# A change to a kernel

A Trainium2 kernel in raw Bass. Each change is traced through the code before it is run; then its result is given, and at the end why.

## The inputs

From the reference program:

~~~python
kernel_name = 'mk_gnn_preln_d2_gnn_r8_1206c7'
~~~

The reference program's inputs, by name, type and shape:

~~~text
x: float32 [12500, 256]
src: int32 [200000]
dst: int32 [200000]
edge_attr_16: float32 [200000, 16]
edge_attr_4: float32 [200000, 4]
L0_gnn_W_up0: float32 [64, 64]
L0_gnn_W_up1: float32 [64, 64]
L0_gnn_M1: float32 [16, 64]
L0_gnn_M2: float32 [64, 64]
L0_gnn_M3: float32 [64, 64]
L0_gnn_M4: float32 [64, 256]
L0_gnn_W_lin0: float32 [64, 64]
L0_gnn_W_lin1: float32 [64, 64]
L0_gnn_Wsc0: float32 [64, 64]
L0_gnn_Wsc1: float32 [64, 64]
L0_gnn_Wc0: float32 [64, 5]
L0_gnn_Wc1: float32 [64, 4]
L0_gnn_WB0: float32 [64, 64]
L0_gnn_WB1: float32 [64, 64]
L0_gnn_gamma0: float32 [64]
L0_gnn_beta0: float32 [64]
L0_gnn_gamma1: float32 [64]
L1_gnn_W1: float32 [256, 256]
L1_gnn_al1: float32 [4, 64]
L1_gnn_ar1: float32 [4, 64]
L1_gnn_b1: float32 [256]
L1_gnn_W2: float32 [256, 256]
L1_gnn_al2: float32 [4, 64]
L1_gnn_ar2: float32 [4, 64]
L1_gnn_b2: float32 [256]
~~~

## The kernel

This version passes the check below. Parts that the changes do not touch are left out, as marked.

~~~python
from contextlib import ExitStack
import numpy as np
import concourse.bass as bass
from concourse import mybir
F32, I32, BF16 = mybir.dt.float32, mybir.dt.int32, mybir.dt.bfloat16
ALU, ACT = mybir.AluOpType, mybir.ActivationFunctionType
X = mybir.AxisListType.X
P = 128
N, E, C, H, HID, R = 12500, 200000, 64, 4, 64, 16
D = 4 * C
NT = -(-N // P)
NP_ = NT * P
NPAIR = NT // 2
NQUAD = -(-NT // 4)
VALID = N - (NT - 1) * P
HALF = 4 * P
SBT = 32
SB = -(-E // (SBT * P))
T = SB * SBT
EP = T * P
TG = 14
TP = T // TG
CH = EP // P
# ... lines 24 to 30 stand in the diff
SPARE = 4
BIG = 1.0e30
SKIP = float(1 << 22)
EPS = 1e-5
assert FILLED > 0 and 0 < LAST <= SBT and EC <= EP and NT % 2 == 0 and T == TG * TP and EP == P * CH and T % 8 == 0 and SB % 2 == 1
class Signal:
    def __init__(self, sem, per=1, inc=1, ahead=0):
        self.sem, self.per, self.inc, self.base = sem, per, inc, ahead * per * inc
    def at(self, i, k=None, back=0):
        k = (self.per if k is None else k) - back * self.per
        return i * (self.per * self.inc) + (self.base + k * self.inc)
class Count:
    def __init__(self, sem):
        self.sem, self.n = sem, 0
# ... lines 45 to 48 left out
def bc(ap, dim, shape):
    return ap.unsqueeze(dim).to_broadcast(shape)
def col(ap, n):
    return bass.IndirectOffsetOnAxis(ap=ap[:, n:n + 1], axis=0)
# ... lines 53 to 58 left out
def program(nc, a, out):
    q = Shared()
    q.a, q.out, q.sems = a, out, []
    top = ExitStack()
    with top:
# ... lines 64 to 67 left out
        def sb(ctx, name, shape, dt=F32):
            return ctx.enter_context(nc.sbuf_tensor(unique(name), shape, dt))
        def pb(ctx, name, shape, dt=F32):
            return ctx.enter_context(nc.psum_tensor(unique(name), shape, dt))
        def sem(name):
            q.sems.append(nc.alloc_semaphore(name=unique(name)))
            return q.sems[-1]
        def dram(name, shape, dt=F32):
            return nc.dram_tensor(name, shape, dt, kind="Internal").ap()
        q.sb, q.pb, q.sem = sb, pb, sem
# ... lines 78 to 88 left out
        q.behind_d = dram("behind", (1 + P * P,))
        q.iota_f = sb(top, "iota_f", [P, P])
        q.ident = sb(top, "ident", [P, P])
        q.seg_add, q.seg_back, q.seg_mul = (sb(top, "seg_" + n, [P, SB * H * (SBT + 1)], BF16) for n in ("add", "back", "mul"))
        q.samep = sb(top, "samep", [P, CH])
        q.chunk_node, q.chunk_at, q.chunk_head, q.chunk_fix = (sb(top, "chunk_" + n, [P, 1], I32) for n in ("node", "at", "head", "fix"))
        q.chunk_link = sb(top, "chunk_link", [P, H])
        q.chunk_whole = sb(top, "chunk_whole", [H, P])
        q.head_idx = sb(top, "head_idx", [TP, TG], I32)
        q.fix_idx = sb(top, "fix_idx", [TP, TG], I32)
        q.row_idx = sb(top, "row_idx", [P, P], I32)
        q.first_idx = sb(top, "first_idx", [P, P], I32)
        q.unit = sb(top, "unit", [P, 2 * H])
        q.eps_c = sb(top, "eps_c", [P, 1])
        q.stat = sb(top, "stat", [P, 4])
        q.wl = sb(top, "wl", [P, 2, C])
        q.wbd, q.wsd = (sb(top, n, [P, 2, P]) for n in ("wbd", "wsd"))
        q.wc, q.gmm = sb(top, "wc", [P, 9]), sb(top, "gmm", [P, 3])
# ... lines 107 to 130 left out
def head(nc, q):
    a, sb, pb = q.a, q.sb, q.pb
    line = a["dst_line"]
    B, XB, EB = 3, 5, 4
    LAG = 6
    with ExitStack() as c:
        ii = sb(c, "ii", [P, P], I32)
        d, dp = sb(c, "d", [TP, TG, P], I32), sb(c, "dp", [TP, TG, 2], I32)
        same, pos, lp = (sb(c, n, [TP, TG, P]) for n in ("same", "pos", "lp"))
# ... lines 140 to 154 left out
        ps = [pb(c, f"ps_s{k}", [P, 4, P]) for k in range(2)]
        hist, pre = pb(c, "hist", [P, P]), pb(c, "pre", [P, 1])
        pT = [pb(c, f"pT{b}", [P, 2, 2 * P]) for b in range(2)]
        pU = [pb(c, f"pU{b}", [P, 2, D]) for b in range(2)]
# ... lines 159 to 168 left out
        own = Count(q.sem("hd_pool"))
        made = {"lay": []}
        lay = [(src, dst, g0) for src, dst in ((lp, q.lastpos), (same, q.whole)) for g0 in range(0, TG, 4)]
# ... lines 172 to 174 left out
        with nc.Block(no_gpsimd_drain=True) as block:
            @block.vector
            def _(eng):
                def flags():
                    n = dv.up(eng.memset(same[:, :, P - 1:P], 0.0))
                    eng.wait_ge(s_d, 32)
                    n = dv.up(eng.tensor_tensor(same[:, :, 0:P - 1], d[:, :, 0:P - 1], d[:, :, 1:P], ALU.is_equal))
# ... lines 182 to 190 left out
                    made["pos"] = dv.up(eng.tensor_scalar(pos[:, :, :], same[:, :, :], -1.0, 1.0, ALU.mult, ALU.add))
                    eng.wait_ge(dv.sem, k)
                    for j, v in enumerate((hi, lo)):
                        made["oh"] = dv.up(eng.tensor_tensor(oh[:, j, :, :], bc(v[:, :], 2, [TP, TG, P]),
                                                             bc(q.iota_f[:TP, :], 1, [TP, TG, P]), ALU.is_equal))
                    eng.wait_ge(dv.sem, made["pos"])
                    n = dv.up(eng.tensor_tensor(pos[:, :, :], pos[:, :, :], bc(q.iota_f[:TP, :], 1, [TP, TG, P]), ALU.mult))
                    eng.wait_ge(dv.sem, n)
                    made["lp"] = dv.up(eng.tensor_tensor_scan(flat(lp), flat(same), flat(pos), 0.0, ALU.mult, ALU.add))
                def counts():
# ... lines 201 to 210 left out
                    made["whole"] = dv.up(eng.tensor_copy(same[:, :, :], bc(wh[:, :], 2, [TP, TG, P])))
# ... lines 212 to 251 left out
                def before(i):
                    here = slice(2 * i, 2 * i + 2)
# ... lines 254 to 258 left out
                    n = dv.up(eng.tensor_tensor(le[:, i % 2, :, :], ends[i % EB][:, :, :], bc(q.node_id[:, here], 2, [P, 2, P]), ALU.is_le))
# ... lines 260 to 272 left out
                for i in range(NPAIR):
# ... lines 274 to 282 left out
                    for j in range(compared(i - 1), compared(i)):
                        before(j)
                eng.wait_ge(dv.sem, made["lay"][-1])
            @block.gpsimd
            def _(eng):
                eng.iota(ii[:, :], pattern=[[1, P]], base=0, channel_multiplier=0).then_inc(s_io, 1)
                n = own.up(eng.memset(q.ident[:, :], 0.0))
                eng.wait_ge(own.sem, n)
                eng.affine_select(out=q.ident[:, :], in_=q.ident[:, :], compare_op=ALU.not_equal, fill=1.0, base=0,
                                  pattern=[[-1, P]], channel_multiplier=1).then_inc(s_id, 1)
                n = own.up(eng.memset(q.upper[:, :], 1.0))
                eng.wait_ge(own.sem, n)
                eng.affine_select(out=q.upper[:, :], in_=q.upper[:, :], compare_op=ALU.is_gt, fill=0.0, base=0,
                                  pattern=[[1, P]], channel_multiplier=-1).then_inc(s_up, 1)
                eng.iota(fi_i[:, :], pattern=[[TP * P, TG]], base=0, channel_multiplier=P).then_inc(s_fi, 1)
                eng.iota(q.chunk_at[:, :], pattern=[[1, 1]], base=-1, channel_multiplier=CE)
                eng.iota(q.node_id[:, :], pattern=[[P, P]], base=0, channel_multiplier=1).then_inc(s_nid, 1)
# ... lines 300 to 302 left out
                for i in range(NPAIR):
                    if i >= EB:
                        eng.wait_ge(s_le, i - EB + 1)
                    for k in range(2):
                        eng.indirect_dma_start(out=ends[i % EB][:, k, :], out_offset=None, in_=a["dst_rows"],
                                               in_offset=col(q.cut_idx, 2 * i + k)).then_inc(s_end[i % EB], 16)
# ... lines 309 to 346 left out
            def _(eng):
# ... lines 348 to 358 left out
                def laid(n):
                    src, dst, g0 = lay[n]
                    eng.wait_ge(dv.sem, max(made["lp"] if src is lp else made["whole"], made["lay"][n - 2] if n > 1 else 0))
# ... lines 362 to 391 left out
            def _(eng):
# ... lines 393 to 397 left out
                for i in range(NPAIR + 1):
# ... lines 399 to 408 left out
                    if i > 0:
# ... lines 410 to 413 left out
                        eng.activation(up[p % B][:, :, :], pU[p % 2][:, :, :], ACT.Copy).then_inc(s_row, 1)
def layer0_edges(nc, q):
    a, sb, pb = q.a, q.sb, q.pb
    B = 4
    K = 2 * B
    BOTH = 3
    with ExitStack() as c:
# ... lines 421 to 423 left out
        at = sb(c, "at", [4 * R, 2, HALF])
        sh = sb(c, "sh", [P, B, 8, 4])
        gb = sb(c, "gb", [P, B, 8, 5, C])
# ... lines 427 to 439 left out
        s_at = [Signal(q.sem(f"at{m}"), inc=16, ahead=1) for m in range(2)]
        s_sh = [Signal(q.sem(f"sh{g}"), inc=16) for g in range(B)]
        s_g = [Signal(q.sem(f"g{k}"), per=4, inc=16) for k in range(K)]
        s_mm = Signal(q.sem("mm"), per=6)
        s_si = Signal(q.sem("si"), per=6)
        s_mm.base = s_si.base = 4
        s_pt = Signal(q.sem("pt"), per=K)
        s_ts = Signal(q.sem("ts"), per=K)
        s_sq = Signal(q.sem("sq"), per=K)
        s_sel = Signal(q.sem("sel"), per=K, ahead=1)
        s_use = Signal(q.sem("use"), per=K, ahead=1)
        s_msg = Signal(q.sem("msg"), per=K, ahead=1)
        s_sum = Signal(q.sem("sum"), per=K, ahead=1)
        s_ev = Signal(q.sem("ev"), per=K, ahead=1)
        s_st = [Signal(q.sem(f"st{k}"), per=2, inc=16, ahead=1) for k in range(4)]
        dv = Signal(q.sem("dv"), per=4 * K, ahead=1)
# ... lines 456 to 466 left out
        with nc.Block() as block:
            @block.sync
            def _(eng):
                for s in s_st:
                    eng.sem_inc(s.sem, s.base)
# ... lines 472 to 475 left out
                def body(i, last):
                    for k in range(1, K + 1):
                        eng.wait_ge(s_ev.sem, s_ev.at(i, k - 1))
                        eng.nop(nofuse=True)
                        eng.dma_start(out_v[i * K + (k - 1), :, :, :], ost[:, (k - 1) % 4, :, :]).then_inc(s_st[(k - 1) % 4].sem, 16)
                        if k in (4, 8) and not last:
                            eng.wait_ge(s_mm.sem, s_mm.at(i, radial[k]))
                            eng.nop(nofuse=True)
                            features(i + 2, k // 4 - 1)
                        if k % 2 == 0 and not last:
                            eng.wait_ge(s_msg.sem, s_msg.at(i, k))
                            eng.nop(nofuse=True)
                            harmonics(i + 1, group(k))
# ... lines 489 to 499 left out
                for m, done in ((0, 1), (1, 4)):
                    eng.wait_ge(s_mm.sem, done)
                    features(1, m)
                over(eng, body)
                eng.wait_ge(s_ev.sem, s_ev.at(SB - 1, K))
                eng.dma_start(out_v[SB * K, :, :, :], ost[:, K % 4, :, :]).then_inc(s_st[K % 4].sem, 16)
                eng.wait_ge(s_st[0].sem, s_st[0].at(SB - 1) + 16)
                for s in s_st[1:]:
                    eng.wait_ge(s.sem, s.at(SB - 1))
                for m in range(2):
                    eng.wait_ge(s_at[m].sem, 16 * (SB + 1))
            @block.gpsimd
            def _(eng):
                def body(i, last):
                    for k in range(1, K + 1):
                        eng.wait_ge(s_use.sem, s_use.at(i, k, back=1))
                        eng.nop(nofuse=True)
                        for j in range(filled(last, k)):
                            eng.indirect_dma_start(out=gb[:, group(k), half(k) + j, 0:4, :].rearrange("p a c -> p (a c)"), out_offset=None,
                                                   in_=q.table0[:, :],
                                                   in_offset=bass.IndirectOffsetOnAxis(ap=q.src[:, (i * K + k - 1) * 4 + j:(i * K + k - 1) * 4 + j + 1], axis=0)).then_inc(s_g[k - 1].sem, 16)
# ... lines 521 to 523 left out
            def _(eng):
                eng.sem_inc(s_sum.sem, s_sum.base - 1)
# ... lines 526 to 539 left out
                def sums(i, k):
# ... lines 541 to 547 left out
                    ins.then_inc(s_sum.sem, 1)
# ... lines 549 to 558 left out
                def body(i, last):
                    for k in range(1, K + 1):
                        if not (last and k == K):
                            eng.wait_ge(s_use.sem, s_use.at(i, k - 1))
                            if k in (4, 8):
                                eng.wait_ge(s_si.sem, s_si.at(i, radial[k] - 1))
                            eng.nop(nofuse=True)
                            paths(k + 1)
                        sums(i, k - 1)
                        if k in radial and not (last and k > 2):
                            eng.wait_ge(s_si.sem, s_si.at(i, radial[k] - 1))
                            if k in (4, 8):
                                m = k // 4 - 1
                                eng.wait_ge(s_at[m].sem, s_at[m].at(i, 1))
                                eng.nop(nofuse=True)
                                first_layer(m)
                            else:
                                eng.nop(nofuse=True)
                                next_layer((k - 1) % 4)
# ... lines 578 to 580 left out
            def _(eng):
                eng.sem_inc(s_ev.sem, s_ev.base - 1)
                eng.sem_inc(s_sel.sem, s_sel.base)
# ... lines 584 to 591 left out
                def choose(i, k):
                    eng.wait_ge(s_sq.sem, s_sq.at(i, k))
                    eng.wait_ge(s_sum.sem, s_sum.at(i, k - 4))
# ... lines 595 to 601 left out
                def evac(i, k):
                    eng.wait_ge(s_sum.sem, s_sum.at(i, k))
                    eng.wait_ge(s_st[k % 4].sem, s_st[k % 4].at(i, k // 4))
                    eng.activation(ost[:, k % 4, :, :], po[:, :, :], ACT.Copy).then_inc(s_ev.sem, 1)
# ... lines 606 to 612 left out
                def body(i, last):
                    for k in range(1, K + 1):
                        if not (last and k == K):
                            if k % 2 == 0:
                                eng.wait_ge(s_sh[group(k + 1)].sem, s_sh[group(k + 1)].at(i + k // K))
                            scaled(i, k + 1)
                        choose(i, k)
                        if not (last and k == K):
                            squares(i, k + 1)
                        evac(i, k - 1)
                        if k in radial and not (last and k > 2):
                            eng.wait_ge(s_mm.sem, s_mm.at(i, radial[k]))
                            silu({0: r[0][:, :, :], 1: r[1][:, :, :], 2: r3[:, 1 - pair(k), :, :]}[k % 4])
# ... lines 626 to 628 left out
            def _(eng):
                eng.sem_inc(s_use.sem, s_use.base - 1)
                eng.memset(m1[:, :], 0.0)
                eng.memset(m23[:, :, :], 0.0).then_inc(s_wz, 1)
                eng.sem_inc(dv.sem, dv.base - 3)
# ... lines 634 to 637 left out
                eng.sem_inc(s_msg.sem, s_msg.base - 1)
                eng.wait_ge(s_w, 160)
                eng.tensor_scalar(m4[:, 3 * C:D], m4[:, 3 * C:D], float(np.float32(1.0) / np.sqrt(np.float32(3.0))), None, ALU.mult).then_inc(s_m4, 1)
# ... lines 641 to 646 left out
                def dot_products(i, k, last):
                    rows, factors = tiles(k)
                    n = filled(last, k)
                    if n > 0:
                        eng.wait_ge(s_g[k - 1].sem, s_g[k - 1].at(i, n))
# ... lines 652 to 659 left out
                def body(i, last):
                    for k in range(1, K + 1):
                        b, n = k % 4, 4 * (k - 1)
                        ahead = not (last and k == K)
                        j, up = (k + 1, 0) if k < K else (1, 1)
                        rows, factors = tiles(k)
                        x0, x1 = rows[:, :, 0, :], rows[:, :, 1:4, :]
                        s1 = bc(factors[:, :, 1:4], 3, [P, 4, 3, C])
                        w = pt[k % 2][:, :, :].rearrange("p t (a c) -> p t a c", c=C)
                        both = parts[:, b:b + 5:4, :, 0, :].rearrange("p s t c -> p t s c")
                        eng.wait_ge(s_ts.sem, s_ts.at(i, k))
                        eng.tensor_tensor(w[:, :, 1, :], x0, w[:, :, 1, :], ALU.mult).then_inc(dv.sem, 1)
                        total(i, k - 1)
                        eng.wait_ge(s_sum.sem, s_sum.at(i, k - 4))
                        eng.wait_ge(dv.sem, dv.at(i, n + 1))
                        eng.tensor_tensor(msg[:, b, :, 1:4, :], bc(w[:, :, 1, :], 2, [P, 4, 3, C]), s1, ALU.mult)
                        if ahead:
                            dot_products(i + up, j, last).then_inc(dv.sem, 1)
                        eng.tensor_tensor(tmp[:, b, :, 1:4, :], x1, bc(w[:, :, 2, :], 2, [P, 4, 3, C]), ALU.mult)
                        if ahead:
                            eng.wait_ge(dv.sem, dv.at(i, n + 2))
                            dot_first(j).then_inc(dv.sem, 1)
                        eng.wait_ge(dv.sem, dv.at(i, n))
                        eng.tensor_tensor(both, rows[:, :, 0::4, :], w[:, :, 0::3, :], ALU.mult).then_inc(s_use.sem, 1)
                        if ahead:
                            eng.wait_ge(dv.sem, dv.at(i, n + 3))
                            dot_second(j).then_inc(dv.sem, 1)
# ... lines 687 to 693 left out
def stitch(nc, q):
    a, sb, pb = q.a, q.sb, q.pb
    CK, W = T // 4, SBT + 1
    with ExitStack() as c:
# ... lines 698 to 701 left out
        cum, cut, cnt, beg, non = (sb(c, n, [P, P]) for n in ("cum_e", "cut_e", "cnt_e", "beg_e", "non_e"))
        tr = pb(c, "tr", [P, 3, 512])[:, :, 0:P]
        lead = sb(c, "lead", [P, CE])
        first, base, after = (sb(c, n, [P, 1]) for n in ("first", "base", "after"))
# ... lines 706 to 722 left out
        with nc.Block(no_gpsimd_drain=True) as block:
# ... lines 724 to 745 left out
            def _(eng):
# ... lines 747 to 749 left out
                def segments(n):
                    if n == 0:
# ... lines 752 to 758 left out
                        eng.tensor_tensor(q.samep[:, 0:CE], c0[:, :], c1[:, :], ALU.is_equal).then_inc(s_seg, 1)
# ... lines 760 to 766 left out
                    elif n == 4:
                        eng.tensor_copy(base[:, :], q.chunk_at[:, :])
                        eng.tensor_scalar(after[:, :], q.samep[:, 0:1], -SKIP, SKIP, ALU.mult, ALU.add)
                        eng.tensor_tensor_scan(lead[:, 1:], q.samep[:, 1:CE], q.samep[:, 1:CE], 1.0, ALU.mult, ALU.mult).then_inc(s_seg, 1)
                    elif n == 5:
                        eng.wait_ge(s_seg, 2)
                        eng.tensor_tensor(q.chunk_link[:, :], q.samep[:, 0:1].to_broadcast([P, H]), lead[:, CE - 1:CE].to_broadcast([P, H]), ALU.mult)
                        eng.tensor_reduce(first[:, :], lead[:, :], X, ALU.add).then_inc(s_seg, 1)
# ... lines 775 to 808 left out
                def carried(x, j):
                    ts = slice(x * CK, (x + 1) * CK)
# ... lines 811 to 814 left out
                    first = 0.0 if x == 0 else cb[:, j, x * CK:x * CK + 1]
# ... lines 816 to 819 left out
                def joined(x, gs):
                    src = ps[(len(pairs) + x) % 2][:TP, :, :]
                    rows = hd[:, gs[0]:gs[-1] + 1, 0:D]
# ... lines 823 to 825 left out
                    eng.tensor_tensor(rows, rows, src.rearrange("p (g j) c -> p g (j c)", j=2), ALU.add).then_inc(s_fin, 1)
# ... lines 827 to 840 left out
            def _(eng):
# ... lines 842 to 851 left out
                def back(x, gs):
# ... lines 853 to 870 left out
            def _(eng):
                def tails_across(x, gs):
                    eng.wait_ge(s_in, x + 1)
                    eng.activation(tT[:, :, across(gs)].rearrange("p j (g t) -> p g j t", t=TP),
                                   ps[x % 2][:, :, 0:TP].rearrange("p (g j) t -> p g j t", j=2), ACT.Copy).then_inc(s_tev, 1)
# ... lines 876 to 882 left out
            def _(eng):
                for g in range(TG):
                    eng.indirect_dma_start(out=hd[:, g, :], out_offset=None, in_=q.sums0_x, element_offset=q.spare,
                                           in_offset=col(q.head_idx, g)).then_inc(s_hd, 16)
# ... lines 887 to 892 left out
def chunk_stitch(nc, q, name):
    sb, pb = q.sb, q.pb
    with ExitStack() as c:
# ... lines 896 to 905 left out
        s_tl, s_hd, s_fix, s_max, s_cm, s_cmT, s_fac, s_exp, s_row, s_dif = (
            q.sem(f"{name}_{n}") for n in ("tl", "hd", "fix", "max", "cm", "cmT", "fac", "exp", "row", "dif"))
# ... lines 908 to 912 left out
        with nc.Block(no_gpsimd_drain=True) as block:
# ... lines 914 to 917 left out
            def _(eng):
                eng.indirect_dma_start(out=hd[:, :], out_offset=None, in_=q.sums1_x, in_offset=col(q.chunk_head, 0)).then_inc(s_hd, 16)
# ... lines 920 to 924 left out
            def _(eng):
# ... lines 926 to 948 left out
                eng.tensor_tensor(by_head(tl[:, 0:D]), by_head(tl[:, 0:D]), bc(rows4[:, AL, :], 2, [P, H, C]), ALU.mult).then_inc(s_tl2, 1)
# ... lines 950 to 991 left out
            def _(eng):
# ... lines 993 to 999 left out
                eng.activation(tT[:, :, :], pt[:, D:2 * D].rearrange("p (j e) -> p j e", j=2), ACT.Copy).then_inc(s_tev, 1)
def tiles_of(g):
    return range(4 * g, min(4 * g + 4, NT))
def layer0_update(nc, q):
    a, sb, pb = q.a, q.sb, q.pb
    RB = 3
    with ExitStack() as c:
# ... lines 1007 to 1009 left out
        rows = q.x
# ... lines 1011 to 1023 left out
        s_row, s_hs = ([q.sem(f"up_{n}{b}") for b in range(RB)] for n in ("row", "hs"))
# ... lines 1025 to 1030 left out
        with nc.Block() as block:
            @block.sync
            def _(eng):
                def load(g):
                    w = width(g)
                    for k in range(2):
                        n0 = 4 * g * P + k * w
                        for h in range(2):
                            eng.dma_start(hs[g % RB][half(k), h::2, 0:w], q.hT_d[half(h), :, n0:n0 + w]).then_inc(s_hs[g % RB], 16)
# ... lines 1040 to 1056 left out
            def _(eng):
                for g in range(NQUAD):
                    if g >= RB:
                        eng.wait_ge(s_pG, g - RB + 1)
                    for x, t in enumerate(tiles_of(g)):
                        eng.indirect_dma_start(out=rows[g % RB][:, x, :], out_offset=None, in_=q.sums0_x, element_offset=q.spare,
                                               in_offset=col(q.row_idx, t)).then_inc(s_row[g % RB], 16)
            @block.vector
            def _(eng):
# ... lines 1066 to 1103 left out
                def scores(k):
# ... lines 1105 to 1108 left out
                    for j, y in enumerate((pp, rr)):
                        eng.tensor_reduce(q.we[:, j, D + k * H:D + (k + 1) * H], y[:, :].rearrange("p (h c) -> p h c", c=C), X, ALU.add).then_inc(s_we, 1)
# ... lines 1111 to 1178 left out
            def _(eng):
                def across(g):
# ... lines 1181 to 1184 left out
                    eng.activation(gT[g % 2][:, :, 0:n], pG[:, :, 0:n], ACT.Copy).then_inc(s_gT, 1)
# ... lines 1186 to 1192 left out
                def results(g):
# ... lines 1194 to 1202 left out
                    eng.activation(q.oT[:, g, :, 0:w], pO[:, :, 0:w], ACT.Copy).then_inc(s_o, 1)
# ... lines 1204 to 1213 left out
def layer0_norm_and_gat_nodes(nc, q):
    a, sb, pb = q.a, q.sb, q.pb
    B = 3
    with ExitStack() as c:
# ... lines 1218 to 1235 left out
        with nc.Block(no_gpsimd_drain=True) as block:
# ... lines 1237 to 1268 left out
            def _(eng):
# ... lines 1270 to 1295 left out
                def results(g):
# ... lines 1297 to 1303 left out
                    eng.tensor_tensor(f[g % 2][:, 0:m, :], pF[:, 0:m, 0:GR], bc(bias[:, :], 1, [P, m, GR]), ALU.add).then_inc(s_f, 1)
# ... lines 1305 to 1310 left out
            def _(eng):
                def back(g):
# ... lines 1313 to 1335 left out
                for g in range(NQUAD + 2):
                    if g < NQUAD:
                        back(g)
# ... lines 1339 to 1343 left out
            def _(eng):
                def normed(g):
# ... lines 1346 to 1348 left out
                    eng.activation(o[:, 1:4, :], o[:, 1:4, :], ACT.Copy, scale=q.stat[:, 2:3]).then_inc(s_n, 1)
# ... lines 1350 to 1366 left out
def gat_output(nc, q, n):
    a, sb, pb = q.a, q.sb, q.pb
    B, F = 4, 3
    with ExitStack() as c:
        rows = [sb(c, f"rows{b}", [P, 4, GR]) for b in range(B)]
        v = [sb(c, f"v{b}", [P, 4, D]) for b in range(B)]
        XB = n
        ex = [pb(c, f"ex{b}", [P, 4, D]) for b in range(XB)]
# ... lines 1375 to 1379 left out
        moved = lambda g, m: 16 * sum(size(y) for y in range(g % m, g + 1, m))
        times = lambda g, m: g // m + 1
        if n == 1:
# ... lines 1383 to 1388 left out
            pZ = pb(c, "pZ", [P, 2, 4 * P])
            pF = pb(c, "pF", [P, 4, 512])
            s_w, s_we, s_pZ, s_h, s_pF, s_f = (q.sem(f"o{n}_" + y) for y in ("w", "we", "pZ", "h", "pF", "f"))
            s_tab, s_sc = ([q.sem(f"o{n}_{y}{b}") for b in range(F)] for y in ("tab", "sc"))
        else:
            rd = pb(c, "rd", [P, 2, 4, H])
            x1 = [sb(c, f"x1{b}", [P, 4, D]) for b in range(B)]
            s_x1, s_out = ([q.sem(f"o{n}_{y}{b}") for b in range(B)] for y in ("x1", "out"))
        with nc.Block(no_gpsimd_drain=n == 1) as block:
            @block.sync
            def _(eng):
                if n == 1:
                    eng.dma_start(bias[:, 0:D], a["L1_gnn_b2"].partition_broadcast(P)).then_inc(s_w, 16)
                    eng.dma_start(we[:, :, 0:D], a["L1_gnn_W2"].rearrange("(j p) c -> p j c", p=P)).then_inc(s_w, 16)
                    for k, y in enumerate(("al", "ar")):
# ... lines 1404 to 1421 left out
            def _(eng):
                def gather(g):
                    if g >= B:
                        eng.wait_ge(s_v, g - B + 1)
                    for i, t in enumerate(tiles_of(g)):
                        eng.indirect_dma_start(out=rows[g % B][:, i, :], out_offset=None, in_=q.sums1_x,
                                               in_offset=col(q.row_idx, t)).then_inc(s_row[g % B], 16)
                def scatter(g):
                    eng.wait_ge(s_f, g + 1)
                    for i, t in enumerate(tiles_of(g)):
                        eng.indirect_dma_start(out=q.er_start, out_offset=col(q.first_idx, t), in_=f[g % F][:, i, FR:GR],
# ... lines 1433 to 1446 left out
            def _(eng):
                def scaled(g):
                    m, r, o = size(g), rows[g % B], v[g % B]
# ... lines 1450 to 1459 left out
                    eng.tensor_tensor(o[:, 0:m, :].rearrange("p t (h c) -> p t h c", c=C), r[:, 0:m, 0:D].rearrange("p t (h c) -> p t h c", c=C),
                                      bc(w, 3, [P, m, H, C]), ALU.mult).then_inc(s_v, 1)
                def elu(g):
# ... lines 1463 to 1466 left out
                    else:
# ... lines 1468 to 1470 left out
                        eng.tensor_tensor(o[:, 0:m, 0:C], e[:, 0:m, 0:C], x1[g % B][:, 0:m, 0:C], ALU.add)
                        u, y = (z[:, 0:m, C:D].rearrange("p t (c x) -> p t c x", x=3) for z in (o, e))
                        eng.tensor_tensor(u, y, x1[g % B][:, 0:m, C:D].rearrange("p t (x c) -> p t c x", c=C), ALU.add).then_inc(s_u, 1)
                if n == 1:
                    eng.memset(bias[:, D:], 0.0)
                    eng.wait_ge(s_w, 64)
                    for k in range(2):
                        m = dv.up(eng.tensor_tensor(wt[:, :, :], we[:, :, 0:D], bc(alr[:, k, :], 1, [P, 2, D]), ALU.mult))
                        eng.wait_ge(dv.sem, m)
                        eng.tensor_reduce(we[:, :, D + k * H:D + (k + 1) * H],
                                          wt[:, :, :].rearrange("p j (h c) -> p j h c", c=C), X, ALU.add).then_inc(s_we, 1)
                        eng.wait_ge(s_we, k + 1)
                def results(g):
# ... lines 1484 to 1488 left out
                    eng.tensor_tensor(f[g % F][:, 0:m, :], pF[:, 0:m, 0:GR], bc(bias[:, :], 1, [P, m, GR]), ALU.add).then_inc(s_f, 1)
# ... lines 1490 to 1498 left out
            def _(eng):
# ... lines 1500 to 1507 left out
                def across(g):
# ... lines 1509 to 1512 left out
                    eng.activation(hT[g % 2][:, :, 0:m], pZ[:, :, 0:m], ACT.Copy).then_inc(s_h, 1)
# ... lines 1514 to 1518 left out
            if n == 1:
                @block.tensor
                def _(eng):
# ... lines 1522 to 1529 left out
                    def features(g):
                        eng.wait_ge(s_h, g + 1)
                        if g > 0:
                            eng.wait_ge(s_f, g)
                        for i in range(size(g)):
                            for j in range(2):
                                ins = eng.matmul(pF[:, i, 0:GR], hT[g % 2][:, j, i * P:(i + 1) * P], we[:, j, :], start=j == 0, stop=j == 1)
                        ins.then_inc(s_pF, 1)
                    eng.wait_ge(s_we, 2)
                    for g in range(NQUAD + 1):
                        if g > 0:
                            features(g - 1)
                        if g < NQUAD:
# ... lines 1543 to 1549 stand in the diff
    with ExitStack() as c:
        held = sb(c, f"held{n}", [P, H, CE])
        ini = sb(c, f"ini{n}", [P, H])
        ix = sb(c, f"ix_g{n}", [P, CE], I32)
        gb = sb(c, f"gb_g{n}", [P, B, SBT, GR])
# ... lines 1555 to 1564 stand in the diff
        s_g = [Signal(q.sem(nm(f"g{p}")), per=SBT, inc=16) for p in range(B)]
        s_ge = [q.sem(nm(f"ge{x}")) for x in range(len(ENDS))]
        s_d = Signal(q.sem(nm("d")))
# ... lines 1568 to 1581 stand in the diff
        with nc.Block(no_gpsimd_drain=True) as block:
            @block.sync
            def _(eng):
                def body(s, p):
                    eng.wait_ge(s_seg.sem, s_seg.at(s))
                    eng.wait_ge(s_sum.sem, s_sum.at(s))
# ... lines 1588 to 1595 stand in the diff
                for x, ts in enumerate((slice(0, SBT), slice(SBT, CE))):
                    eng.dma_start(ix[:, ts], a["src_chunks"][:, ts]).then_inc(s_ix[x], 16)
                eng.dma_start(ch, q.er_start[0:EC, :].rearrange("(p e) h -> p (e h)", p=P)).then_inc(s_ch, 16)
                eng.dma_start(q.sums1_x[EC:, 0:D], a[f"L1_gnn_b{n}"].unsqueeze(0).to_broadcast([EP + 1 - EC, D])).then_inc(s_none, 16)
                eng.dma_start(q.sums1_x[EC:EP, D:GR].rearrange("(p r) c -> p r c", p=P), bc(q.unit[:, :], 1, [P, (EP - EC) // P, GR - D])).then_inc(s_none, 16)
                eng.dma_start(q.sums1_x[EP:, D:GR], q.unit[0:1, :]).then_inc(s_none, 16)
                for s in range(SB - 2):
                    body(s, s % B)
                for x, e in enumerate(ENDS):
                    end(x, *e)
                for p in range(B):
                    eng.wait_ge(s_st[p].sem, s_st[p].base + 16 * (sum(1 for s in range(SB - 2) if s % B == p)
                                                                 + sum(len(stores(x, t0, t1)) for x, (s, t0, t1) in enumerate(ENDS) if s % B == p)))
                eng.wait_ge(s_none, 48)
            @block.gpsimd
            def _(eng):
                def rows(s, j, p, signal):
                    eng.indirect_dma_start(out=gb[:, p, j, 0:FR], out_offset=None, in_=q.table1[:, :],
                                           in_offset=bass.IndirectOffsetOnAxis(ap=ix[:, s * SBT + j:s * SBT + j + 1], axis=0)).then_inc(signal, 16)
                def free(s, i, p):
                    if p == B - 1:
                        eng.wait_ge(s_held, H * SPANS)
# ... lines 1618 to 1624 stand in the diff
                    for j in range(SBT):
                        rows(s, j, s % B, s_g[s % B].sem)
                for x, (s, t0, t1) in enumerate(ENDS):
                    if t0 == 0:
                        free(s, s // B, s % B)
                    for j in range(t0, t1):
# ... lines 1631 to 1637 stand in the diff
                    eng.wait_ge(s_den.sem, s_den.at(s))
# ... lines 1639 to 1655 stand in the diff
                        nonlocal made
                        made += 1
                        ins.then_inc(s_dv, 1)
                        return made
                    def after(k):
                        eng.wait_ge(s_dv, k)
                    rows = gb[:, p, :, :]
                    here = bass.ds(first, m)
                    add_m, back_m, mul_m = masks
# ... lines 1665 to 1671 stand in the diff
                    eng.wait_ge(s_seg.sem, s_seg.at(s, back=1))
                    eng.tensor_copy(lead(ee), carry(mm_))
                    eng.wait_ge(*arrived)
                    k_el = own(eng.tensor_tensor(x, rows[:, t0:t1, D:FR].rearrange("p t h -> p h t"), held[:, :, here], ALU.add))
                    after(k_el)
                    k_el = own(eng.scalar_tensor_tensor(x, x, 0.2, x, ALU.mult, ALU.max))
                    after(k_el)
                    k_fs = own(eng.tensor_tensor_scan(line(fs, m), add_m, line(ee, m), -BIG, ALU.add, ALU.max))
                    after(k_fs)
                    k_mm = own(eng.tensor_tensor_scan(line(mm_, m)[:, ::-1], back_m, line(fs, m)[:, ::-1], -BIG, ALU.add, ALU.max))
# ... lines 1682 to 1713 stand in the diff
                    m = t1 - t0
                    add, back, mul = (y[:, :].rearrange("p (h t) -> p h t", h=H) for y in masks)
                    flags = q.samep[:, s * SBT + t0:s * SBT + t1]
                    eng.memset(add[:, :, 0:1], -BIG).then_inc(s_mask, 1)
                    eng.memset(back[:, :, 0:1], -BIG).then_inc(s_mask, 1)
                    eng.memset(mul[:, :, 0:1], 0.0).then_inc(s_mask, 1)
                    eng.tensor_copy(mul[:, :, 1:], bc(flags, 1, [P, H, m])).then_inc(s_mask, 1)
                    eng.tensor_scalar(add[:, :, 1:], bc(flags, 1, [P, H, m]), BIG, -BIG, ALU.mult, ALU.add).then_inc(s_mask, 1)
                    eng.tensor_scalar(back[:, :, 1:], bc(flags[:, ::-1], 1, [P, H, m]), BIG, -BIG, ALU.mult, ALU.add).then_inc(s_mask, 1)
                eng.wait_ge(s_ini, 16)
                eng.wait_ge(s_ch, 16)
                for x, e0 in enumerate(range(0, CE, SPAN)):
                    es = slice(e0, min(e0 + SPAN, CE))
                    for h in range(H):
                        first = ini[:, h:h + 1] if x == 0 else held[:, h, e0 - 1:e0]
                        if x > 0:
                            eng.wait_ge(s_held, (x - 1) * H + h + 1)
                        eng.tensor_tensor_scan(held[:, h, es], q.samep[:, es], ch.rearrange("p (e h) -> p e h", h=H)[:, es, h], first, ALU.mult, ALU.add).then_inc(s_held, 1)
                eng.wait_ge(s_held, H * SPANS)
# ... lines 1733 to 1750 stand in the diff
    from concourse import mybir as _mybir
    from concourse.bass_utils import run_bass_kernel_spmd as _run
    by_plane = lambda y: _np.concatenate([y[:, :C], y[:, C:].reshape(-1, C, 3).transpose(0, 2, 1).reshape(-1, 3 * C)], axis=1)
    x = by_plane(_np.asarray(inputs["x"]))
    src, dst = _np.asarray(inputs["src"]), _np.asarray(inputs["dst"])
    pad = EP - E
    srcp = _np.concatenate([src, _np.zeros(pad + SPARE * 1024, src.dtype)])
    dstp = _np.concatenate([dst, _np.full(pad, N, dst.dtype)])
    rbf = _np.concatenate([_np.asarray(inputs["edge_attr_16"]), _np.zeros((pad + SPARE * 1024, R), _np.float32)])
    sh = _np.concatenate([_np.asarray(inputs["edge_attr_4"]), _np.zeros((pad + SPARE * 1024, 4), _np.float32)])
    arrays = {
        "x": _np.concatenate([x, _np.zeros((NP_ - N, D), x.dtype)]),
        "src_tiles": srcp[:EP].reshape(T, P).T,
        "src_chunks": _np.concatenate([srcp[:EC].reshape(P, CE), _np.zeros((P, CH - CE + 2 * SBT), src.dtype)], axis=1),
# ... lines 1765 to 1780 left out
~~~

## The check

Each version is built for the chip and then run in the instruction-level simulator with its race detector on. The run must end, and the outputs must be finite and agree with the reference within bounds. A version can fail by a data race, a semaphore race, a deadlock, NaN or inf, wrong values, a read of memory that it has not written, or a refusal by the build. The simulator fills memory that was never written with NaN and refuses most reads of bytes that still belong to an earlier tile. The race detector takes semaphore waits and drains, with what follows from them, as order. Queue order serves between TensorE's matmuls and transposes, except in the row-tile case below; on another engine it does not order a compute instruction's write after an earlier compute instruction's read, whatever the distance. It also counts as data races, when nothing orders them, two engines on one PSUM bank and 32-partition quadrant, reads included; two matmuls from different row tiles of one tiling mode into one bank and quadrant; and two Pool instructions in which different Q7 cores both read or both write the same 16 partitions, the cores being counted from each operand's start partition. A wait on an engine's compute instruction covers its earlier compute instructions. Most reads of SBUF or PSUM bytes last written under another tensor's name are refused, padding included.

## Change 1, to the kernel above

~~~diff
--- before.py
+++ after.py
@@ -24,7 +24,7 @@
 CE = -(-E // P)
 EC = P * CE
 LAST = CE - (SB - 1) * SBT
-ENDS = [(SB - 2, 0, 16), (SB - 2, 16, SBT)] + [(SB - 1, t, min(t + m, LAST)) for t, m in ((0, 15), (15, 17)) if t < LAST]
+ENDS = [(SB - 2, 0, 16), (SB - 2, 16, SBT)] + [(SB - 1, t, min(t + m, LAST)) for t, m in ((0, 16), (16, 16)) if t < LAST]
 FILLED = min(8, CE - (T - 8))
 GR = D + 2 * H
 FR = D + H
@@ -1543,7 +1543,7 @@
                             turned(g)
 def gat_edges(nc, q, n):
     a, sb, pb = q.a, q.sb, q.pb
-    NQ, B, W = SBT // 4, 3, SBT + 1
+    NQ, B, W = SBT // 8, 3, SBT + 1
     LOOPS = (SB - 2) // B
     SPAN = 224
     SPANS = -(-CE // SPAN)
@@ -1555,10 +1555,13 @@
         ch = gb[:, B - 1, :, :].rearrange("p t f -> p (t f)")[:, 0:CE * H]
         ee, dn = (sb(c, f"{x}{n}", [P, H, W]) for x in ("ee", "dn"))
         fs, mm_, ww = (pb(c, f"{x}{n}", [P, H, W]) for x in ("fs", "mm_", "ww"))
-        wv = [pb(c, f"wv{k}_{n}", [P, 4, D]) for k in range(2)]
+        wv = pb(c, f"wv_{n}", [P, 8 * D])
+        tot = [sb(c, f"tot{k}_{n}", [P, 8 * D]) for k in range(2)]
+        going = [sb(c, f"going{k}_{n}", [P, 8 * D], BF16) for k in range(2)]
+        short = {m: sb(c, f"short{m}_{n}", [P, m * D], BF16) for m in sorted({(t1 - t0) % 8 for _, t0, t1 in ENDS} - {0})}
         same = sb(c, f"same_g{n}", [P, SBT])
         end_masks = [[sb(c, f"end_{y}{x}_{n}", [P, H * (t1 - t0 + 1)], BF16) for y in ("add", "back", "mul")] for x, (_, t0, t1) in enumerate(ENDS)]
-        acc = sb(c, f"acc_g{n}", [P, D])
+        acc = pb(c, f"acc_g{n}", [P, D])
         nm = lambda x: f"{x}_g{n}"
         s_ini, s_ch, s_held, s_none = (q.sem(nm(x)) for x in ("ini", "ch", "held", "none"))
         s_ix = [q.sem(nm(f"ix{x}")) for x in range(2)]
@@ -1568,14 +1571,19 @@
         s_w = Signal(q.sem(nm("w")))
         s_den = Signal(q.sem(nm("den")))
         s_seg = Signal(q.sem(nm("seg")), ahead=1)
-        s_sum = Signal(q.sem(nm("sum")), per=NQ, ahead=2)
+        s_sum = Signal(q.sem(nm("sum")), per=NQ, ahead=1)
+        s_scan = Signal(q.sem(nm("scan")), per=NQ, ahead=1)
+        s_go = Signal(q.sem(nm("go")), per=NQ)
+        s_col = q.sem(nm("col"))
         s_st = [Signal(q.sem(nm(f"st{p}")), inc=16, ahead=1) for p in range(B)]
         s_dv = q.sem(nm("dv"))
         s_mask = q.sem(nm("mask"))
         out_v = q.sums1.rearrange("(p e) c -> p e c", p=P)
-        quads = lambda t0, t1: [slice(t, min(t + 4, t1)) for t in range(t0, t1, 4)]
-        stores = lambda x, t0, t1: [(ts, k + 1) for k, ts in enumerate(quads(t0, t1))] if x == len(ENDS) - 1 else [(slice(t0, t1), len(quads(t0, t1)))]
-        summed = lambda x: s_sum.at(SB - 2, 0) + sum(len(quads(t0, t1)) for _, t0, t1 in ENDS[:x])
+        octs = lambda t0, t1: [slice(t, min(t + 8, t1)) for t in range(t0, t1, 8)]
+        stores = lambda x, t0, t1: [(ts, k + 1) for k, ts in enumerate(octs(t0, t1))] if x == len(ENDS) - 1 else [(slice(t0, t1), len(octs(t0, t1)))]
+        done = lambda x: sum(len(octs(t0, t1)) for _, t0, t1 in ENDS[:x])
+        summed = lambda x: s_sum.at(SB - 2, 0) + done(x)
+        by_row = lambda y, m: y[:, 0:m * D].rearrange("p (c t) -> p t c", t=m)
         line = lambda y, m: y[:, :, :].rearrange("p h t -> p (h t)")[:, 0:H * (m + 1)]
         heads = lambda y, m: line(y, m).rearrange("p (h t) -> p h t", h=H)
         assert SB % B == 1 and B == 3
@@ -1588,8 +1596,8 @@
                     eng.dma_start(out_v[:, s * SBT:(s + 1) * SBT, :], gb[:, p, :, :]).then_inc(s_st[p].sem, 16)
                 def end(x, s, t0, t1):
                     eng.wait_ge(s_seg.sem, s_seg.at(SB - 2 + x))
-                    for ts, done in stores(x, t0, t1):
-                        eng.wait_ge(s_sum.sem, summed(x) + done)
+                    for ts, last in stores(x, t0, t1):
+                        eng.wait_ge(s_sum.sem, summed(x) + last)
                         eng.dma_start(out_v[:, s * SBT + ts.start:s * SBT + ts.stop, :], gb[:, s % B, ts, :]).then_inc(s_st[s % B].sem, 16)
                 for s in s_st:
                     eng.sem_inc(s.sem, s.base)
@@ -1618,7 +1626,6 @@
                     if s < 2:
                         eng.wait_ge(s_ix[s], 16)
                     eng.wait_ge(s_st[p].sem, s_st[p].at(i, back=1))
-                    eng.wait_ge(s_sum.sem, s_sum.at(s, 1, back=2))
                 eng.indirect_dma_start(out=ini[:, :], out_offset=None, in_=q.er_d, in_offset=col(q.chunk_node, 0)).then_inc(s_ini, 16)
                 for s in range(SB - 2):
                     free(s, s // B, s % B)
@@ -1631,7 +1638,10 @@
                         rows(s, j, s % B, s_ge[x])
             @block.scalar
             def _(eng):
-                def body(s, p, t0, t1):
+                def spread(s, k, first, scanned):
+                    eng.wait_ge(s_scan.sem, scanned)
+                    eng.activation(going[k % 2][:, :].rearrange("p (c t) -> p c t", t=8)[:, :, 1:], bc(q.samep[:, bass.ds(first + 1, 7)], 1, [P, D, 7]), ACT.Copy).then_inc(s_go.sem, 1)
+                def body(s, p, t0, t1, before, ahead):
                     m = t1 - t0
                     eng.wait_ge(s_d.sem, s_d.at(s))
                     eng.activation(heads(ww, m), heads(ee, m), ACT.Exp).then_inc(s_w.sem, 1)
@@ -1639,17 +1649,29 @@
                     for k, y in enumerate((dn, mm_)):
                         ins = eng.activation(gb[:, p, t0:t1, D + k * H:D + (k + 1) * H], heads(y, m)[:, :, 1:].rearrange("p h t -> p t h"), ACT.Copy)
                     ins.then_inc(s_seg.sem, 1)
+                    for k, ts in enumerate(octs(t0, t1)):
+                        eng.wait_ge(s_scan.sem, before + k + 1)
+                        eng.activation(gb[:, p, ts, 0:D], by_row(tot[k % 2], ts.stop - ts.start), ACT.Copy).then_inc(s_sum.sem, 1)
+                        if ahead[k] is not None:
+                            spread(s, k, ahead[k], before + k + 1)
                 eng.sem_inc(s_seg.sem, s_seg.base)
+                eng.wait_ge(s_col, 1)
+                for k in range(2):
+                    spread(0, k, 8 * k, s_scan.base)
+                starts = lambda s: [(s * SBT + 8 * (k + 2)) for k in range(NQ)]
                 with eng.Fori(0, LOOPS) as i:
                     for p in range(B):
-                        body(i * B + p, p, 0, SBT)
+                        body(i * B + p, p, 0, SBT, s_scan.at(i * B + p, 0), starts(i * B + p))
                 for p in range(B - 1):
-                    body(LOOPS * B + p, p, 0, SBT)
+                    body(LOOPS * B + p, p, 0, SBT, s_scan.at(LOOPS * B + p, 0), starts(LOOPS * B + p))
+                pieces = [(s * SBT + ts.start, ts.stop - ts.start == 8) for s, t0, t1 in ENDS for ts in octs(t0, t1)] + 2 * [(0, False)]
                 for x, (s, t0, t1) in enumerate(ENDS):
-                    body(SB - 2 + x, s % B, t0, t1)
+                    n0 = done(x)
+                    body(SB - 2 + x, s % B, t0, t1, s_scan.at(SB - 2, 0) + n0,
+                         [pieces[n0 + k + 2][0] if pieces[n0 + k + 2][1] else None for k in range(len(octs(t0, t1)))])
             @block.vector
             def _(eng):
-                def body(s, p, t0, t1, first, masks, arrived, before, behind, m_before):
+                def body(s, p, t0, t1, first, masks, arrived, before, m_last, m_before, go):
                     m = t1 - t0
                     made = 0
                     def own(ins):
@@ -1665,7 +1687,7 @@
                     lead = lambda y: heads(y, m)[:, :, 0:1]
                     carry = lambda y: heads(y, m_before)[:, :, m_before:m_before + 1]
                     x = heads(ee, m)[:, :, 1:]
-                    eng.wait_ge(s_sum.sem, before)
+                    eng.wait_ge(s_scan.sem, before)
                     eng.nop(nofuse=True)
                     eng.sem_clear(s_dv)
                     eng.tensor_copy(same[:, 0:m], q.samep[:, here])
@@ -1682,32 +1704,48 @@
                     after(k_mm)
                     eng.tensor_tensor(heads(ee, m), heads(ee, m), heads(mm_, m), ALU.subtract).then_inc(s_d.sem, 1)
                     eng.wait_ge(s_w.sem, s_w.at(s))
+                    behind = by_row(tot[1], m_last)[:, m_last - 1, :]
                     eng.tensor_tensor(acc[:, :].rearrange("p (h c) -> p h c", c=C), behind.rearrange("p (h c) -> p h c", c=C),
                                       lead(ww).to_broadcast([P, H, C]), ALU.mult)
+                    blocks = octs(0, m)
                     def weighted(k):
-                        n = min(4, m - 4 * k)
-                        f = rows[:, t0 + 4 * k:t0 + 4 * k + n, 0:D].rearrange("p t (h c) -> p t h c", c=C)
-                        w = heads(ww, m)[:, :, 1 + 4 * k:1 + 4 * k + n].rearrange("p h t -> p t h")
-                        return eng.tensor_tensor(wv[k % 2][:, 0:n, :].rearrange("p t (h c) -> p t h c", c=C), f, bc(w, 3, [P, n, H, C]), ALU.mult)
+                        ts = blocks[k]
+                        n = ts.stop - ts.start
+                        f = rows[:, t0 + ts.start:t0 + ts.stop, 0:D].rearrange("p t (h c) -> p t h c", c=C)
+                        w = heads(ww, m)[:, :, 1 + ts.start:1 + ts.stop].rearrange("p h t -> p t h")
+                        return eng.tensor_tensor(by_row(wv, n).rearrange("p t (h c) -> p t h c", c=C), f, bc(w, 3, [P, n, H, C]), ALU.mult)
                     k_w = own(weighted(0))
                     after(k_w)
                     k_dn = own(eng.tensor_tensor(lead(ww), lead(ww), carry(dn), ALU.mult))
                     after(k_dn)
                     eng.tensor_tensor_scan(line(dn, m), mul_m, line(ww, m), 0.0, ALU.mult, ALU.add).then_inc(s_den.sem, 1)
-                    for t in range(m):
-                        k, j = divmod(t, 4)
-                        row = acc[:, :] if t == 0 else rows[:, t0 + t - 1, 0:D]
-                        eng.drain()
-                        ins = eng.scalar_tensor_tensor(rows[:, t0 + t, 0:D], row, same[:, t:t + 1], wv[k % 2][:, j, :], ALU.mult, ALU.add)
-                        if t == m - 1:
-                            ins.then_inc(s_sum.sem, min(2, len(quads(t0, t1))))
-                        if j == 0 and 4 * (k + 1) < m:
-                            if k == 0:
-                                weighted(1)
-                            else:
-                                weighted(k + 1).then_inc(s_sum.sem, 1)
-                eng.sem_inc(s_sum.sem, s_sum.base)
-                eng.memset(gb[:, B - 1, SBT - 1, 0:D], 0.0)
+                    for k, ts in enumerate(blocks):
+                        t, n = ts.start, ts.stop - ts.start
+                        row = acc[:, :] if k == 0 else by_row(tot[(k - 1) % 2], 8)[:, 7, :]
+                        top = by_row(wv, n)[:, 0, :]
+                        if k > 0:
+                            eng.wait_ge(s_scan.sem, before + k)
+                            after(k_w)
+                        k_s = own(eng.scalar_tensor_tensor(top, row, same[:, t:t + 1], top, ALU.mult, ALU.add))
+                        eng.wait_ge(s_sum.sem, before + k - 1)
+                        if n == 8:
+                            eng.wait_ge(s_go.sem, go + k + 1)
+                        after(k_s)
+                        mask = going[k % 2] if n == 8 else short[n]
+                        eng.tensor_tensor_scan(tot[k % 2][:, 0:n * D], mask[:, :], wv[:, 0:n * D], 0.0, ALU.mult, ALU.add).then_inc(s_scan.sem, 1)
+                        if k + 1 < len(blocks):
+                            k_w = own(weighted(k + 1))
+                for y in going:
+                    ins = eng.memset(y[:, :].rearrange("p (c t) -> p c t", t=8)[:, :, 0:1], 0.0)
+                ins.then_inc(s_col, 1)
+                for s, t0, t1 in ENDS:
+                    if (t1 - t0) % 8:
+                        m = (t1 - t0) % 8
+                        y = short[m][:, :].rearrange("p (c t) -> p c t", t=m)
+                        eng.memset(y[:, :, 0:1], 0.0).then_inc(s_mask, 1)
+                        eng.tensor_copy(y[:, :, 1:], bc(q.samep[:, s * SBT + t1 - m + 1:s * SBT + t1], 1, [P, D, m - 1])).then_inc(s_mask, 1)
+                eng.memset(tot[1][:, :], 0.0)
+                eng.sem_inc(s_scan.sem, s_scan.base)
                 eng.memset(dn[:, :, :], 0.0)
                 eng.memset(mm_[:, :, :], -BIG)
                 for masks, (s, t0, t1) in zip(end_masks, ENDS):
@@ -1733,18 +1771,19 @@
                 def whole(i, p):
                     s = i * B + p
                     body(s, p, 0, SBT, s * SBT, [y[:, bass.ds(s * (H * W), H * W)] for y in (q.seg_add, q.seg_back, q.seg_mul)],
-                         (s_g[p].sem, s_g[p].at(i)), s_sum.at(s, 0), gb[:, (p - 1) % B, SBT - 1, 0:D], SBT)
+                         (s_g[p].sem, s_g[p].at(i)), s_scan.at(s, 0), 8, SBT, s_go.at(s, 0))
                 with eng.Fori(0, LOOPS) as i:
                     for p in range(B):
                         whole(i, p)
                 for p in range(B - 1):
                     whole(LOOPS, p)
-                eng.wait_ge(s_mask, 6 * len(ENDS))
+                eng.wait_ge(s_mask, 6 * len(ENDS) + 2 * len(short))
                 for x, (s, t0, t1) in enumerate(ENDS):
                     p = s % B
                     body(SB - 2 + x, p, t0, t1, s * SBT + t0, [y[:, :] for y in end_masks[x]],
-                         (s_ge[x], 16 * (t1 - t0)), summed(x),
-                         gb[:, p, t0 - 1, 0:D] if t0 else gb[:, (p - 1) % B, SBT - 1, 0:D], ENDS[x - 1][2] - ENDS[x - 1][1] if x else SBT)
+                         (s_ge[x], 16 * (t1 - t0)), s_scan.at(SB - 2, 0) + done(x),
+                         8 - (-(ENDS[x - 1][2] - ENDS[x - 1][1])) % 8 if x else 8, ENDS[x - 1][2] - ENDS[x - 1][1] if x else SBT,
+                         s_go.at(SB - 2, 0) + sum(ts.stop - ts.start == 8 for _, u0, u1 in ENDS[:x] for ts in octs(u0, u1)))
 def kernel(**inputs):
     import numpy as _np
     import concourse.bacc as _bacc
~~~

### Trace

1. Hunks in order.
- `ENDS`: the last superblock splits at 16, not 15.
- `gat_edges` constants: `NQ` 8 → 4.
- Buffers: `wv` is one PSUM tensor of 8*D, and `tot`, `going` and `short` are new in SBUF. `acc` moves to PSUM.
- Signals: `s_sum` becomes per=NQ, ahead=1. `s_scan`, `s_go` and `s_col` are new. Quads become octs.
- Sync `end`: a rename only.
- Pool `free`: loses its `s_sum` wait.
- Scalar: gains `spread` and the copy of `tot` into `gb`, which now increments `s_sum`.
- Vector body: per-row adds become one scan per block of 8. Its start waits on `s_scan`, and the setup section changes its increments.
- Calls at the end: new `before`, `m_last` and `go` values.

2. Constants. SB = ceil(200000/4096) = 49 and CE = 1563, so LAST = 1563 - 1536 = 27. `ENDS` = (47,0,16), (47,16,32), (48,0,16), (48,16,27). Octs give 2 blocks each, and the last end has sizes 8 and 3. `short` = {3}. The whole bodies are s = 0..46, with 4 blocks each.

3. PSUM space. `fs`, `mm_` and `ww` are 528 B each, `wv` is 8192 B (4 banks) and `acc` is 1024 B. Rounded up to banks this makes 3 + 4 + 1 = 8 banks, which is exactly the capacity, so it fits.

4. SBUF space, in bytes. In `gat_edges`: gb 101376, held 25008, ini 16, ix 6252, ee and dn 1056, tot 16384, going 8192, short 1536, same 128, end masks 1512. These sum to 161460. The printed top-level tensors are seg 38808, samep 6272 and about 5364 of small ones, which makes 50444. The total is 211904, against about 212,800 usable (about 208 KiB). That leaves about 900 B. Lines 107 to 130 are left out and might hold more, so the sum cannot be completed; no refusal is shown.

5. Operands. For k == 0, `row = acc[:, :]` is in PSUM, and `top = by_row(wv, n)[:, 0, :]` is in PSUM as well. The instruction `scalar_tensor_tensor(top, row, same[...], top, ...)` therefore has two PSUM tensor inputs. The Trainium skill's PSUM page says a VectorE instruction may take at most one, and that the second is read as zeros with no error reported. It describes silent misbehaviour, not a refusal. The exposure is wrong values if execution gets that far. Whether the builder refuses is not stated.
The other Vector instructions pair one PSUM operand with SBUF: `behind` is `tot` with `lead(ww)`, `weighted` takes `gb` with `ww`, and the scan takes a BF16 mask in SBUF with `wv`.

6. `s_scan` values. The base is 4, and `at(s, 0)` = 4s + 4. Vector issues `eng.sem_inc(s_scan.sem, s_scan.base)` in its setup. Body 0 waits for 4, which is met. Body 1 waits for 8, after four scans. Ends wait for 192, 194, 196 and 198. With 47*4 = 188 scans plus the base, 192 is met. These counts agree.

7. `s_go` and `s_col`. Scalar waits `s_col >= 1`, given by the memsets of the zero columns. Then `spread(0, 0, 0, 4)` and `spread(0, 1, 8, 4)` wait for s_scan = 4, which Vector's sem_inc gives. They raise `s_go` to 2. Body 0 block 0 waits `go + 1` = 1 and block 1 waits 2. Both are met. Later masks follow two blocks behind, after scan k has read `going[k % 2]`.

8. `s_sum` values. `Signal(..., per=NQ, ahead=1)` gives base = 4, so `at(0)` = 8 and `at(s, 0)` = 4s + 4. Which instructions increment it? The old Vector setup had `eng.sem_inc(s_sum.sem, s_sum.base)`, and the diff deletes that line. The line added near it is `eng.sem_inc(s_scan.sem, s_scan.base)`, for another semaphore.
- Sync increments the bases of `s_st` only.
- Scalar increments `s_seg.base` only.
- Pool has none in its printed lines.
- The `Signal` class only stores a number and issues nothing.
- The whole of `gat_edges` is printed between listing and diff, so no hidden line supplies it.
The only increment left is Scalar's copy, `.then_inc(s_sum.sem, 1)`, one per block.

9. First trip with that value. Vector body 0 has before = 4. At k = 0 it performs the top add, then `eng.wait_ge(s_sum.sem, before + k - 1)`, which is s_sum >= 3. `s_sum` is 0. Scalar would raise it only after `eng.wait_ge(s_scan.sem, before + k + 1)`, which is s_scan >= 5. `s_scan` is 4 from the base and reaches 5 only by the scan behind Vector's wait. So Vector waits on Scalar and Scalar waits on Vector.

10. Could something else break the cycle? Scalar's `spread` increments `s_go` only. Sync waits `s_sum.at(0)` = 8 and does not increment. Pool's `free(3)` waits on a store that Sync has not issued. No other engine raises either semaphore. With the base of 4 the arithmetic would be consistent (scan k needs k - 1 evacuations), which confirms that the threshold assumes the missing increment.

11. Remaining places. Pool's removed `s_sum` wait protected the last row of a previous slot, which was read as `behind`; `behind` now reads `tot[1]`. Slot reuse is held by `s_st`, whose store follows Scalar's copies. `tot[1]` is zeroed for the first body. In the setup, `short[3]` adds 2 increments to `s_mask`, and the wait is 24 + 2 = 26, which matches. The old last row's `same` and `samep` uses keep their indices. No additional fault is shown here.

12. Weighing. The hang at the first scan of body 0 is certain on every schedule, since s_sum needs 3 and holds 0. The two-PSUM-input add comes just before it, but it would show as wrong values only in outputs that a hung run never delivers, unless the builder refuses it. The SBUF total is tight but unresolved. The forecast is a deadlock, with a build refusal as the lesser possibility.

Verdict before the run: it deadlocks (chance of passing: 3 in 100).

### Result

The version was refused by the build.

~~~text
AssertionError: scalar_tensor_tensor: in0 and in1 cannot both be in PSUM; an instruction reads at most one non-scalar input from PSUM (copy one to SBUF first)
  line 1672, in gat_edges: @block.vector
  line 1777, in _: whole(i, p)
  line 1773, in whole: body(s, p, 0, SBT, s * SBT, [y[:, bass.ds(s * (H * W), H * W)] for y in (q.seg_add, q.seg_back, q.seg_mul)],
  line 1729, in body: k_s = own(eng.scalar_tensor_tensor(top, row, same[:, t:t + 1], top, ALU.mult, ALU.add))
~~~

## Why change 1 failed

Another version passed the same check. Against the failing version:

~~~diff
--- before.py
+++ after.py
@@ -1561,7 +1561,6 @@
         short = {m: sb(c, f"short{m}_{n}", [P, m * D], BF16) for m in sorted({(t1 - t0) % 8 for _, t0, t1 in ENDS} - {0})}
         same = sb(c, f"same_g{n}", [P, SBT])
         end_masks = [[sb(c, f"end_{y}{x}_{n}", [P, H * (t1 - t0 + 1)], BF16) for y in ("add", "back", "mul")] for x, (_, t0, t1) in enumerate(ENDS)]
-        acc = pb(c, f"acc_g{n}", [P, D])
         nm = lambda x: f"{x}_g{n}"
         s_ini, s_ch, s_held, s_none = (q.sem(nm(x)) for x in ("ini", "ch", "held", "none"))
         s_ix = [q.sem(nm(f"ix{x}")) for x in range(2)]
@@ -1705,6 +1704,8 @@
                     eng.tensor_tensor(heads(ee, m), heads(ee, m), heads(mm_, m), ALU.subtract).then_inc(s_d.sem, 1)
                     eng.wait_ge(s_w.sem, s_w.at(s))
                     behind = by_row(tot[1], m_last)[:, m_last - 1, :]
+                    acc = tot[0][:, 0:D]
+                    eng.wait_ge(s_sum.sem, before - 1)
                     eng.tensor_tensor(acc[:, :].rearrange("p (h c) -> p h c", c=C), behind.rearrange("p (h c) -> p h c", c=C),
                                       lead(ww).to_broadcast([P, H, C]), ALU.mult)
                     blocks = octs(0, m)
@@ -1724,16 +1725,17 @@
                         row = acc[:, :] if k == 0 else by_row(tot[(k - 1) % 2], 8)[:, 7, :]
                         top = by_row(wv, n)[:, 0, :]
                         if k > 0:
-                            eng.wait_ge(s_scan.sem, before + k)
                             after(k_w)
                         k_s = own(eng.scalar_tensor_tensor(top, row, same[:, t:t + 1], top, ALU.mult, ALU.add))
-                        eng.wait_ge(s_sum.sem, before + k - 1)
+                        if k > 0:
+                            eng.wait_ge(s_sum.sem, before + k - 1)
                         if n == 8:
                             eng.wait_ge(s_go.sem, go + k + 1)
                         after(k_s)
                         mask = going[k % 2] if n == 8 else short[n]
                         eng.tensor_tensor_scan(tot[k % 2][:, 0:n * D], mask[:, :], wv[:, 0:n * D], 0.0, ALU.mult, ALU.add).then_inc(s_scan.sem, 1)
                         if k + 1 < len(blocks):
+                            eng.wait_ge(s_scan.sem, before + k + 1)
                             k_w = own(weighted(k + 1))
                 for y in going:
                     ins = eng.memset(y[:, :].rearrange("p (c t) -> p c t", t=8)[:, :, 0:1], 0.0)
@@ -1746,6 +1748,7 @@
                         eng.tensor_copy(y[:, :, 1:], bc(q.samep[:, s * SBT + t1 - m + 1:s * SBT + t1], 1, [P, D, m - 1])).then_inc(s_mask, 1)
                 eng.memset(tot[1][:, :], 0.0)
                 eng.sem_inc(s_scan.sem, s_scan.base)
+                eng.sem_inc(s_sum.sem, s_sum.base)
                 eng.memset(dn[:, :, :], 0.0)
                 eng.memset(mm_[:, :, :], -BIG)
                 for masks, (s, t0, t1) in zip(end_masks, ENDS):
~~~

The deciding rule is in the message and also in the PSUM page of the Trainium skill: a VectorE instruction may take at most one non-scalar input from PSUM. Change 1 moved `acc` from `sb(...)` to `acc = pb(c, f"acc_g{n}", [P, D])`. The add also reads `wv`, which is in PSUM, so the move breaks that rule.

In body 0, at k = 0, `row = acc[:, :]` is in PSUM, and `top = by_row(wv, n)[:, 0, :]` is a slice of the PSUM tensor `wv`. The call `eng.scalar_tensor_tensor(top, row, same[:, t:t + 1], top, ALU.mult, ALU.add)` passes `row` as in0 and `top` as in1. The builder asserts at this first `whole(i, p)`, while the instruction is being constructed. For k > 0 `row` comes from `tot` in SBUF and would be legal.

The repair deletes the PSUM `acc` and writes `acc = tot[0][:, 0:D]`, which is SBUF. This cures the operand fault. Because `tot[0]` is also read by Scalar's evacuation, the added `eng.wait_ge(s_sum.sem, before - 1)` orders the overwrite after that read; for body 0 it asks for 3, which the restored `eng.sem_inc(s_sum.sem, s_sum.base)` supplies. In the kernel before change 1 `acc` was an SBUF tensor, so `wv` was the only PSUM input of the old row add, which kept it legal.

On a chip. The build refuses this version, so no program exists and nothing reaches a chip.

The trace in hindsight. Step 5 found the exact instruction and operands, but then said "It describes silent misbehaviour, not a refusal" and left the builder open. Step 12 ranked the hang first on that basis. The check names a refusal by the build among the failures and builds each version before it is run. The builder reaches this call before any semaphore can count, so a refusal should have ranked above a run-time hang.

The missing `s_sum` base in steps 8 to 10 is real in the printed code: the need of 3 against 0 is sound arithmetic. It was not run. The passing version does not have it, since it restores the `sem_inc`.

Step 11 is incomplete. In the failing version block k + 1's `weighted` writes `wv` with no wait on the scan that reads `wv`; the wait on `s_scan` came only after that write, at the next k > 0. The check says queue order does not order a write after an earlier read on such an engine. The repair moves that wait ahead of `weighted(k + 1)`. Not run either.

To carry over. When a change moves a tensor into PSUM or adds an in-place operation there, list in0 and in1 of every VectorE instruction that reads it, including the first-trip alias; two in PSUM is a build refusal, ranked ahead of any run-time hang.
